# A change to a kernel

A Trainium2 kernel in Tile for eight cores. Each change is traced through the code before it is run; then its result is given, and at the end why.

## The inputs

From the reference program:

~~~python
kernel_name = 'mk_adaln_ffn_d2_seqx_r4_bd91c2'
~~~

The reference program's inputs, by name, type and shape, before any split over the cores:

~~~text
x: bfloat16 [128, 64, 1024]
cond_128: bfloat16 [128, 128]
fside_S_0: bfloat16 [64]
L0_cond_W0: bfloat16 [128, 128]
L0_cond_b0: bfloat16 [128]
L0_cond_W1: bfloat16 [128, 128]
L0_cond_b1: bfloat16 [128]
L0_cond_W2: bfloat16 [128, 8]
L0_cond_b2: bfloat16 [8]
L0_cond_weight: bfloat16 [8, 64, 64, 1]
L0_cond_bias_k: bfloat16 [8, 64]
L0_ffn_W_base: bfloat16 [1024, 1024]
L0_ffn_b_base: bfloat16 [1024]
L0_ffn_W_gate: bfloat16 [8, 1024]
L0_ffn_W_thr: bfloat16 [1, 1024]
L0_ffn_b_thr: bfloat16 [1]
L0_ffn_A: bfloat16 [8, 16, 1024]
L0_ffn_B: bfloat16 [8, 1024, 16]
L1_cond_weight: bfloat16 [64, 16, 9]
L1_cond_c_weight: bfloat16 [64, 128]
L1_ffn_gate_w: bfloat16 [8, 1024]
L1_ffn_base_w: bfloat16 [1024, 1024]
L1_ffn_base_b: bfloat16 [1024]
L1_ffn_lora_A: bfloat16 [8, 16, 1024]
L1_ffn_lora_B: bfloat16 [8, 1024, 16]
~~~

## The kernel

This version passes the check below.

~~~python
from contextlib import ExitStack
from concourse import bass, mybir
from concourse.libnrt import (
    PhysicalAddress,
    get_dma_mask_from_physical,
    logical_to_physical_core_id,
)
from concourse.masks import make_identity
ALU = mybir.AluOpType
ACTF = mybir.ActivationFunctionType
AX = mybir.AxisListType
BF = mybir.dt.bfloat16
F32 = mybir.dt.float32
U32 = mybir.dt.uint32
ET = mybir.EngineType
SHARD8 = ("core_a", "core_b", "hbm")
NT = 8
def input_shard_spec():
    return {
        "x": (SHARD8, None, None),
        "cond_128": (SHARD8, None),
        "L0_ffn_W_base": (SHARD8, None),
        "L1_ffn_base_w": (SHARD8, None),
    }
def _bc(ap, axis, n):
    ap = ap.unsqueeze(axis)
    shape = list(ap.shape)
    shape[axis] = n
    return ap.to_broadcast(shape)
def _rows(ap):
    return ap.rearrange("(m c) d -> c m d", c=16)
def kernel(tc, ins, outs):
    nc = tc.nc
    x, out = ins["x"], outs[0]
    xf = x[:, :, :].rearrange("b s d -> (b s) d")
    of = out[:, :, :].rearrange("b s d -> (b s) d")
    recv = nc.dram_tensor("recv_rows", [8, NT // 2, 128, 1024], BF)
    cdram = nc.dram_tensor("ctxrows", [16, 64], F32)
    pdram = nc.dram_tensor("toep", [16, 24 * 64], BF)
    with (
        tc.sbuf_pool(name="const", bufs=1) as cp,
        tc.sbuf_pool(name="work", bufs=2) as wp,
        tc.psum_pool(name="pacc", bufs=4) as pacc,
        tc.psum_pool(name="pye", bufs=2) as pye,
        tc.psum_pool(name="pg", bufs=2) as pg,
        ExitStack() as es,
    ):
        w1T = [cp.tile([128, 8, 512], BF, name=f"w1T{i}") for i in range(2)]
        w0T = [cp.tile([128, 8, 512], BF, name=f"w0T{h}") for h in range(2)]
        land = [
            (t, lo, lo + 512, cp.tile([128, 7, 512], BF, name=f"land{t}_{lo}"))
            for t in range(NT // 2, NT)
            for lo in (0, 512)
        ]
        cc = es.enter_context(
            tc.collective(
                replica_groups=[list(range(8))],
                shared_outs=[recv[:, :, :, :], *(w[:] for w in w0T + w1T)] + [buf[:] for *_, buf in land],
                sems=NT + 10,
            )
        )
        def ps_acc(dt=F32):
            return pacc.tile([128, 512 if dt == F32 else 1024], dt, name="acc", tag="acc")
        def ps_ye(dt=F32):
            return pye.tile([128, 512 if dt == F32 else 1024], dt, name="ye", tag="ye")
        def ps_g(dt=F32):
            return pg.tile([128, 512 if dt == F32 else 1024], dt, name="g", tag="g")
        es.enter_context(
            tc.manual_schedule(engines={ET.PE, ET.DVE, ET.Activation, ET.Pool, ET.SP})
        )
        emb = cp.tile([16, 128], BF, name="emb")
        xt = [None] * NT
        cW0 = cp.tile([128, 128], BF, name="cW0")
        cW1 = cp.tile([128, 128], BF, name="cW1")
        cW2 = cp.tile([128, 8], BF, name="cW2")
        cb0 = cp.tile([128, 1], BF, name="cb0")
        cb1 = cp.tile([128, 1], BF, name="cb1")
        cb2 = cp.tile([128, 8], BF, name="cb2")
        kw = cp.tile([64, 8, 64], BF, name="kw")
        kb = cp.tile([8, 64], BF, name="kb")
        w0n = cp.tile([128, 1024], BF, name="w0n")
        a0n = cp.tile([128, 1024], BF, name="a0n")
        a1n = cp.tile([128, 1024], BF, name="a1n")
        g0n = cp.tile([9, 1024], BF, name="g0n")
        bthr = cp.tile([128, 1], BF, name="bthr")
        b0n = cp.tile([128, 8, 8, 16], BF, name="b0n")
        b1n = cp.tile([128, 8, 8, 16], BF, name="b1n")
        pt = cp.tile([16, 24, 64], BF, name="pt")
        brow = cp.tile([1, 1024], BF, name="brow")
        bb1 = cp.tile([128, 1024], BF, name="bb1")
        ctx = cp.tile([128, 16, 64], F32, name="ctx")
        w1n = cp.tile([128, 1024], BF, name="w1n")
        g1n = cp.tile([8, 1024], BF, name="g1n")
        cvw = cp.tile([64, 16, 9], BF, name="cvw")
        ctw = cp.tile([64, 128], BF, name="ctw")
        fsb = cp.tile([16, 64], BF, name="fsb")
        ones = cp.tile([128, 128], BF, name="ones")
        dum = cp.tile([128, 2], F32, name="dum")
        ident = cp.tile([128, 128], BF, name="ident")
        iota = cp.tile([128, 8], F32, name="iota")
        mask = cp.tile([128, 2], F32, name="mask")
        nbthr = cp.tile([128, 1], F32, name="nbthr")
        xc = [cp.tile([128, 8, 130], BF, name=f"xc{i}") for i in range(3)]
        def load_x(t):
            xt[t] = wp.tile([128, 1024], BF, name="xt", bufs=6)
            nc.sync.dma_start(out=xt[t][:], in_=_rows(xf[t * 128 : (t + 1) * 128, :]))
        def load_b(bn, name):
            nc.sync.dma_start(
                out=bn[:].rearrange("j e q r -> j e (q r)"),
                in_=ins[name][:, :, :].rearrange("e (j q) r -> j e (q r)", q=8),
            )
        nc.vector.memset(dum[:], 0.0)
        nc.vector.memset(ones[:], 1.0)
        nc.vector.memset(pt[:], 0.0)
        make_identity(nc, ident[:])
        nc.scalar.activation(dum[:, 0:1], dum[:, 0:1], ACTF.Gelu)
        nc.sync.dma_start(out=emb[:], in_=ins["cond_128"][:, :])
        nc.sync.dma_start(out=cW0[:], in_=ins["L0_cond_W0"][:, :])
        nc.sync.dma_start(out=cb0[:], in_=ins["L0_cond_b0"][:].unsqueeze(1))
        nc.sync.dma_start(out=cW1[:], in_=ins["L0_cond_W1"][:, :])
        nc.sync.dma_start(
            out=kw[:], in_=ins["L0_cond_weight"][:, :, :, :].rearrange("k o i u -> o k (i u)")
        )
        nc.sync.dma_start(out=cW2[:], in_=ins["L0_cond_W2"][:, :])
        nc.gpsimd.dma_start(out=cb1[:], in_=ins["L0_cond_b1"][:].unsqueeze(1))
        nc.gpsimd.dma_start(out=cb2[:], in_=ins["L0_cond_b2"][:].partition_broadcast(128))
        nc.gpsimd.dma_start(out=kb[:], in_=ins["L0_cond_bias_k"][:, :])
        nc.gpsimd.dma_start(out=ctw[:], in_=ins["L1_cond_c_weight"][:, :])
        nc.gpsimd.dma_start(out=fsb[:], in_=ins["fside_S_0"][:].partition_broadcast(16))
        nc.gpsimd.dma_start(out=bthr[:], in_=ins["L0_ffn_b_thr"][:].partition_broadcast(128))
        nc.sync.dma_start(
            out=w0n[:], in_=ins["L0_ffn_W_base"][:, :].rearrange("(j r) d -> r j d", r=8)
        )
        load_x(0)
        nc.sync.dma_start(out=a0n[:], in_=ins["L0_ffn_A"][:, :, :].rearrange("e r d -> (e r) d"))
        nc.sync.dma_start(out=g0n[0:8, :], in_=ins["L0_ffn_W_gate"][:, :])
        nc.sync.dma_start(out=g0n[8:9, :], in_=ins["L0_ffn_W_thr"][:, :])
        nc.sync.dma_start(out=w1n[:], in_=ins["L1_ffn_base_w"][:, :])
        nc.sync.dma_start(out=brow[0:1, :], in_=ins["L0_ffn_b_base"][:].unsqueeze(0))
        nc.sync.dma_start(out=cvw[:], in_=ins["L1_cond_weight"][:, :, :])
        load_x(1)
        nc.gpsimd.iota(
            iota[:], pattern=[[1, 8]], base=0, channel_multiplier=0,
            allow_small_or_imprecise_dtypes=True,
        )
        for b in xc:
            nc.gpsimd.memset(b[0:64, :, 0:1], 0.0)
            nc.gpsimd.memset(b[64:128, :, 128:129], 0.0)
        def warm(n):
            p = ps_acc()
            for i in range(n):
                nc.tensor.matmul(p[:, 0:128], ones[:], ones[:], start=True, stop=True)
        warm(14)
        nc.vector.tensor_reduce(
            mask[:], ident[:].rearrange("p (c b g) -> p b c g", c=16, b=2), AX.XY, ALU.add
        )
        embT = cp.tile([128, 16], BF, name="embT")
        p = ps_g(BF)
        nc.tensor.transpose(p[:, 0:16], emb[:], ident[0:16, 0:16])
        nc.vector.tensor_copy(embT[:], p[:, 0:16])
        warm(5)
        h1 = cp.tile([128, 16], BF, name="h1")
        p = ps_g()
        nc.tensor.matmul(p[:, 0:16], cW0[:], embT[:], start=True, stop=True)
        nc.scalar.activation(h1[:], p[:, 0:16], ACTF.Gelu, bias=cb0[:])
        warm(6)
        h2 = cp.tile([128, 16], BF, name="h2")
        h2b = cp.tile([128, NT, 16, 2, 4], BF, name="h2b")
        p = ps_g()
        nc.tensor.matmul(p[:, 0:16], cW1[:], h1[:], start=True, stop=True)
        nc.scalar.activation(
            h2b[:, 0, :, :, :], _bc(_bc(p[:, 0:2], 1, 16), 3, 4), ACTF.Gelu, bias=cb1[:]
        )
        nc.scalar.activation(h2[:], p[:, 0:16], ACTF.Gelu, bias=cb1[:])
        nc.scalar.activation(dum[:, 1:2], h2[:, 0:1], ACTF.Exp)
        kwd = cp.tile([64, 8, 16, 2, 4], BF, name="kwd")
        for b in range(2):
            nc.vector.tensor_copy(kwd[:, :, :, b, :], kw[:].rearrange("o k (g c) -> o k c g", c=16))
        warm(8)
        kwT = cp.tile([128, 8, 64], F32, name="kwT")
        h2v = h2[:].rearrange("p (t b) -> p t b", b=2)
        lg = cp.tile([128, NT, 8], F32, name="lg")
        att = cp.tile([128, NT, 8], F32, name="att")
        mx = cp.tile([128, NT], F32, name="mx")
        sm = cp.tile([128, NT], F32, name="sm")
        mr = cp.tile([128, NT, 2], F32, name="mr")
        def att_logits(t0, t1, p):
            for t in range(t0, t1):
                nc.tensor.matmul(
                    p[:, t * 8 : (t + 1) * 8],
                    h2b[:, t, :, :, :].rearrange("p c b g -> p (c b g)"),
                    cW2[:], start=True, stop=True,
                )
            nc.vector.tensor_tensor(
                lg[:, t0:t1, :], p[:, t0 * 8 : t1 * 8].rearrange("p (t k) -> p t k", k=8),
                _bc(cb2[:], 1, t1 - t0), ALU.add,
            )
        att_logits(0, 1, ps_g())
        pk = ps_ye(BF)
        for k in range(8):
            nc.tensor.transpose(
                pk[:, k * 64 : (k + 1) * 64],
                kwd[:, k, :, :, :].rearrange("p c b g -> p (c b g)"),
                ident[0:64, 0:64],
            )
        nc.vector.reduce_max(mx[:, 0:1], lg[:, 0, :], AX.X, negate=True)
        nc.scalar.activation(
            att[:, 0, :], lg[:, 0, :], ACTF.Exp, bias=mx[:, 0:1], accum_out=sm[:, 0:1]
        )
        nc.vector.tensor_copy(
            kwT[:].rearrange("p k (c g) -> p k c g", c=16),
            pk[:, 0:512].rearrange("p (k g c) -> p k c g", k=8, g=4),
        )
        def att_scale(t0, t1):
            nc.vector.reciprocal(sm[:, t0:t1], sm[:, t0:t1])
            nc.vector.tensor_tensor(
                mr[:, t0:t1, :], _bc(mask[:], 1, t1 - t0), _bc(sm[:, t0:t1], 2, 2), ALU.mult
            )
        kbT = cp.tile([128, 8], F32, name="kbT")
        def aggregate(t, scale=None):
            prod = wp.tile([128, 8, 64], F32, name="prod", bufs=1)
            nc.vector.tensor_tensor(prod[:], kwT[:], _bc(att[:, t, :], 2, 64), ALU.mult)
            if scale:
                scale()
            pb = small("pb", 8)
            nc.vector.tensor_tensor(pb[:], att[:, t, :], kbT[:], ALU.mult)
            agw, agb = small("agw", 64), small("agb")
            nc.vector.tensor_reduce(agw[:], prod[:].rearrange("p k o -> p o k"), AX.X, ALU.add)
            nc.vector.tensor_reduce(agb[:], pb[:], AX.X, ALU.add)
            bd = wp.tile([128, 128], BF, name="bd")
            nc.vector.tensor_tensor(
                bd[:].rearrange("p (c b g) -> p c b g", c=16, b=2),
                _bc(agw[:].rearrange("p (c g) -> p c g", c=16), 2, 2),
                _bc(_bc(mr[:, t, :], 1, 16), 3, 4),
                ALU.mult,
            )
            dg = wp.tile([128, 128], BF, name="dg")
            nc.vector.tensor_scalar(dg[:], ident[:], agb[:], sm[:, t : t + 1], ALU.mult, ALU.mult)
            return bd, dg
        def small(name, n=1, dt=F32):
            return wp.tile([128, n], dt, name=name)
        def cond(t, bd, dg):
            yT = wp.tile([128, 8, 128], BF, name="yT")
            ps = []
            for h in range(2):
                p = ps_ye()
                for k in range(4):
                    kk = h * 4 + k
                    nc.tensor.matmul(
                        p[:, k * 128 : (k + 1) * 128],
                        xt[t][:, kk * 128 : (kk + 1) * 128], bd[:], start=True, stop=True,
                    )
                ps.append(p)
            pgb = ps_g()
            nc.tensor.matmul(pgb[:, 0:128], ones[:], dg[:], start=True, stop=True)
            agbc = wp.tile([128, 128], BF, name="agbc")
            nc.scalar.copy(agbc[:], pgb[:, 0:128])
            for h, p in enumerate(ps):
                nc.vector.tensor_tensor(
                    yT[:, h * 4 : h * 4 + 4, :], p[:].rearrange("p (k n) -> p k n", k=4),
                    _bc(agbc[:], 1, 4), ALU.add,
                )
            return yT
        def residual0(t):
            xb = wp.tile([128, 1024], F32, name="xb")
            nc.gpsimd.tensor_tensor(xb[:], xt[t][:], bb0[:], ALU.add)
            return xb
        def gate_pass(yT, ag, n):
            p = ps_g()
            for k in range(8):
                nc.tensor.matmul(
                    p[:, 0:n], yT[:, k, :], ag[:, k, 0:n], start=(k == 0), stop=(k == 7)
                )
            return p
        def weighted(p, scale, w):
            hw = wp.tile([128, 8, 16], BF, name="hw")
            nc.vector.scalar_tensor_tensor(
                hw[:], p[:, 0:128].rearrange("p (e r) -> p e r", e=8), scale[:], _bc(w[:], 2, 16),
                ALU.mult, ALU.mult,
            )
            return hw
        def transposed(hw):
            pt_ = ps_g(BF)
            nc.tensor.transpose(pt_[:, 0:128], hw[:].rearrange("p e r -> p (e r)"), ident[:])
            hwT = wp.tile([128, 128], BF, name="hwT")
            nc.scalar.copy(hwT[:], pt_[:, 0:128])
            return hwT
        def gate0_top(p):
            z = small("z")
            nc.scalar.activation(z[:], p[:, 136:137], ACTF.Exp, bias=nbthr[:], scale=-1.0)
            nm = small("nm")
            nc.vector.reduce_max(nm[:], p[:, 128:136], AX.X, negate=True)
            e, s = small("e", 8), small("s")
            nc.scalar.activation(e[:], p[:, 128:136], ACTF.Exp, bias=nm[:], accum_out=s[:])
            nc.vector.tensor_scalar(z[:], z[:], 1.0, None, ALU.add)
            nc.vector.reciprocal(z[:], z[:])
            return p, z, e, s
        def gate0_rest(p, z, e, s):
            nc.vector.tensor_scalar(z[:], z[:], s[:], 0.125, ALU.mult, ALU.mult)
            u, ws = small("u", 8), small("ws")
            nc.vector.tensor_scalar(u[:], e[:], z[:], 0.0, ALU.subtract, ALU.max)
            nc.vector.reduce_sum(ws[:], u[:], AX.X)
            nc.vector.scalar_tensor_tensor(ws[:], ws[:], 0.0, ws[:], ALU.is_equal, ALU.add)
            nc.vector.reciprocal(ws[:], ws[:])
            return weighted(p, ws, u)
        def gate1_top(p):
            m8, i8 = small("m8", 8), small("i8", 8, U32)
            nc.vector.max(m8[:], p[:, 128:136])
            d = small("d")
            nc.vector.tensor_tensor(d[:], m8[:, 1:2], m8[:, 0:1], ALU.subtract)
            ee = small("ee")
            nc.scalar.activation(ee[:], d[:], ACTF.Exp)
            nc.vector.max_index(i8[:], m8[:], p[:, 128:136])
            fi = small("fi", 2)
            nc.vector.tensor_copy(fi[:], i8[:, 0:2])
            one, two = small("one", 8), small("two", 8)
            nc.vector.tensor_scalar(one[:], iota[:], fi[:, 0:1], 2.0, ALU.is_equal, ALU.mult)
            nc.vector.tensor_scalar(two[:], iota[:], fi[:, 1:2], 2.0, ALU.is_equal, ALU.mult)
            return p, ee, one, two
        def gate1_rest(p, ee, one, two):
            d = small("d2")
            nc.vector.tensor_scalar(d[:], ee[:], 1.0, None, ALU.add)
            w = small("w1", 8)
            nc.vector.scalar_tensor_tensor(w[:], two[:], ee[:], one[:], ALU.mult, ALU.add)
            nc.vector.reciprocal(d[:], d[:])
            return weighted(p, d, w)
        def base(yT, rhs, h, middle=None, at=4, more=()):
            p = ps_acc()
            for k in range(8):
                for m, i in ((middle, at), *more):
                    if k == i and m:
                        m()
                nc.tensor.matmul(p[:], yT[:, k, :], rhs(k, h), start=(k == 0), stop=False)
            return p
        def rhs0(k, h):
            return w0T[h][:, :, k * 64 : (k + 1) * 64].rearrange("p b (r j) -> p r b j", r=4)
        def rhs1(k, h):
            kk = k % 4
            return w1T[k // 4][:, h * 4 : h * 4 + 4, kk * 128 : (kk + 1) * 128]
        def lora(p, hwT, bt, h):
            nc.tensor.matmul(p[:], hwT[:], bt[:, h * 512 : (h + 1) * 512], start=False, stop=True)
        def evac0(h, p, x1, xb):
            xbv = xb[:].rearrange("p (j r) -> p r j", r=8)
            nc.vector.tensor_tensor(
                x1[:, h * 4 : h * 4 + 4, :], p[:].rearrange("p (r j) -> p r j", r=4),
                xbv[:, h * 4 : h * 4 + 4, :], ALU.add,
            )
        def shuffle(t, h, x1):
            X = xc[t % 3]
            for r in range(4 * h, 4 * h + 4):
                lo = 0 if r < 4 else 1
                q = 4 + r if r < 4 else r - 4
                (nc.sync if h else nc.gpsimd).dma_start(
                    out=X[q * 16 : q * 16 + 16, :, lo : lo + 128], in_=x1[:, r, :]
                )
        def residual1(x1):
            x1b = wp.tile([128, 8, 128], F32, name="x1b", bufs=3)
            nc.gpsimd.tensor_tensor(
                x1b[:], x1[:], bb1[:].rearrange("p (j r) -> p r j", r=8), ALU.add
            )
            return x1b
        def conv(t):
            X = xc[t % 3]
            y1 = wp.tile([128, 8, 128], BF, name="y1")
            for b in range(2):
                p = ps_ye()
                for g in range(4):
                    for i in range(2):
                        nc.tensor.matmul(
                            p[:, g * 128 : (g + 1) * 128],
                            X[:, b * 4 + g, i : i + 128],
                            tz[i][:, :, g * 16 : (g + 1) * 16],
                            start=(i == 0), stop=(i == 1),
                        )
                nc.vector.tensor_tensor(
                    y1[:].rearrange("p r (o b g) -> p b g r o", b=2, g=4)[:, b],
                    p[:].rearrange("p (g r o) -> p g r o", g=4, r=8),
                    _bc(ctx[:, 2 * t + b, :].rearrange("p (g o) -> p g o", g=4), 2, 8),
                    ALU.add,
                )
            return y1
        def evac1(p, o, x1b, lo, hi):
            xv = x1b[:].rearrange("p r j -> p j r")
            nc.vector.tensor_tensor(
                o[:, lo:hi].rearrange("p (j r) -> p j r", r=8),
                p[:, 0 : hi - lo].rearrange("p (j r) -> p j r", r=8),
                xv[:, lo // 8 : hi // 8, :], ALU.add,
            )
        done = cc.sems[NT + 9]
        counts = {}
        def send(o, lo, hi, place, sem, first=False, own=False):
            for arm in tc.SwitchCoreId([ET.Pool], n=256):
                r = arm.logical % 8
                if r == 0:
                    if first:
                        cc.wait_entry_barrier(synchronizes=[recv[:, :, :, :]])
                    cc.wait_inc(sem, 4 * 8 + 3 * 16, acquire=[place(0)])
                    continue
                dst = logical_to_physical_core_id(arm.logical - r, arm.node_id_4, trn_type="TRN2")
                pa = PhysicalAddress.from_phys(dst, node_id=arm.node_id_4)
                mask = get_dma_mask_from_physical(arm.pa.phys, dst)
                counts[arm.logical] = bin(mask).count("1")
                cc.remote_dma(
                    place(r), o[:, lo:hi], remote_sem=sem,
                    pid=pa.pnc, routing_id=pa.rid, dma_engine_mask=mask,
                    **(dict(local_sem=done) if own else {}),
                )
        def in_dram(t):
            return lambda r: _rows(recv[r, t, :, :]) if r else recv[1:8, t, :, :]
        def in_sbuf(buf):
            return lambda r: buf[:, r - 1, :] if r else buf[:]
        ofr = of.rearrange("(r n) d -> r n d", r=8)
        def on_rank0(engine):
            return (a for a in tc.SwitchCoreId([engine], n=256) if a.logical % 8 == 0)
        def store_own(t, o, lo, hi):
            for _ in on_rank0(ET.SP):
                nc.sync.dma_start(out=_rows(ofr[0, t * 128 : (t + 1) * 128, lo:hi]), in_=o[:, lo:hi])
        def store_dram(t):
            for _ in on_rank0(ET.SP):
                for r in range(1, 8):
                    nc.sync.dma_start(out=ofr[r, t * 128 : (t + 1) * 128, :], in_=recv[r, t, :, :])
        def store_sbuf(place, engine, queue, ranks):
            t, lo, hi, buf = place
            for _ in on_rank0(engine):
                for r in ranks:
                    queue.dma_start(
                        out=_rows(ofr[r, t * 128 : (t + 1) * 128, lo:hi]), in_=buf[:, r - 1, :]
                    )
        def gate_weights(an, gn, ng, name, perm, copy, pool=ps_g):
            ag = cp.tile([128, 8, 144], BF, name=name)
            if perm:
                asrc = an[:].rearrange("p (j r) -> p r j", r=8)
                gsrc = gn[:].rearrange("p (j r) -> p r j", r=8)
                blk = lambda s, k: s[:, 7 - k, :]
            else:
                asrc, gsrc = an[:], gn[:]
                blk = lambda s, k: s[:, k * 128 : (k + 1) * 128]
            p = pool(BF)
            for k in range(8):
                nc.tensor.transpose(p[:, k * 128 : (k + 1) * 128], blk(asrc, k), ident[:])
            copy(ag[:, :, 0:128], p[:].rearrange("p (k j) -> p k j", k=8))
            p = pool(BF)
            for k in range(8):
                nc.tensor.transpose(p[:, k * 16 : k * 16 + ng], blk(gsrc, k), ident[0:ng, 0:ng])
            copy(
                ag[:, :, 128 : 128 + ng],
                p[:, 0:128].rearrange("p (k j) -> p k j", k=8)[:, :, 0:ng],
            )
            return ag
        def lora_permute(bn):
            bq = wp.tile([128, 8, 8, 16], BF, name="bq")
            nc.gpsimd.tensor_copy(bq[:], bn[:].rearrange("j e q r -> j q e r"))
            return bq
        def lora_b(bq, name, natural, copy, pool=ps_ye):
            bt = cp.tile([128, 1024], BF, name=name)
            p = pool(BF)
            for q in range(8):
                nc.tensor.transpose(
                    p[:, q * 128 : (q + 1) * 128], bq[:, q, :, :].rearrange("p e r -> p (e r)"), ident[:]
                )
            if natural:
                copy(bt[:].rearrange("p (j q) -> p q j", q=8), p[:].rearrange("p (q j) -> p q j", q=8))
            else:
                copy(bt[:], p[:])
            return bt
        act, dve = nc.scalar.copy, nc.vector.tensor_copy
        local = cc.sems[NT + 6]
        def spread(dst, src, sem):
            cc.remote_dma_broadcast_einops(
                dst[:], src, remote_sem=cc.sems[sem], repeat="R p c -> S p R c", local_sem=local
            )
            cc.wait_inc(cc.sems[sem], 16, acquire=[dst[:]])
        kbd = cp.tile([8, 16, 2, 4], BF, name="kbd")
        for b in range(2):
            nc.gpsimd.tensor_copy(kbd[:, :, b, :], kb[:].rearrange("k (g c) -> k c g", c=16))
        w0mine = cp.tile([128, 2, 512], BF, name="w0mine")
        p = ps_acc(BF)
        for k in range(8):
            nc.tensor.transpose(
                p[:, k * 128 : (k + 1) * 128], w0n[:, k * 128 : (k + 1) * 128], ident[:]
            )
        for h, copy in enumerate((dve, act)):
            copy(
                w0mine[:, h, :].rearrange("p (k c) -> p k c", k=8),
                p[:].rearrange("p (k h c) -> p h k c", k=8, h=2)[:, h],
            )
        for h in range(2):
            spread(w0T[h], w0mine[:, h, :], NT + 2 + h)
        for b in range(2):
            nc.gpsimd.tensor_copy(h2b[:, 1:NT, :, b, :], _bc(_bc(h2v[:, 1:NT, b], 2, 16), 3, 4))
        p = ps_ye(BF)
        nc.tensor.transpose(p[:, 0:8], kbd[:].rearrange("p c b g -> p (c b g)"), ident[0:8, 0:8])
        def first_scale():
            nc.vector.reciprocal(sm[:, 0:1], sm[:, 0:1])
            nc.vector.tensor_copy(kbT[:], p[:, 0:8])
            nc.vector.tensor_tensor(mr[:, 0, :], mask[:], _bc(sm[:, 0], 1, 2), ALU.mult)
        bd, dg = aggregate(0, first_scale)
        warm(6)
        ag0 = gate_weights(a0n, g0n, 9, "ag0", False, act)
        att_logits(1, NT, ps_acc())
        l, a = lg[:, 1:NT, :], att[:, 1:NT, :]
        nc.vector.tensor_reduce(mx[:, 1:NT], l, AX.X, ALU.max)
        nc.vector.tensor_tensor(l, l, _bc(mx[:, 1:NT], 2, 8), ALU.subtract)
        yT = cond(0, bd, dg)
        nc.scalar.activation(a, l, ACTF.Exp)
        p = ps_g(BF)
        nc.tensor.transpose(p[:, 0:64], ctw[:], ident[0:64, 0:64])
        ctT = cp.tile([128, 64], BF, name="ctT")
        act(ctT[:], p[:, 0:64])
        cs = cp.tile([16, 64], F32, name="cs")
        p = ps_g(BF)
        for k in range(9):
            nc.tensor.transpose(p[0:16, k * 64 : (k + 1) * 64], cvw[:, :, k], ident[0:64, 0:64])
        nc.scalar.copy(pt[:, 7:16, :], p[0:16, 0:576].rearrange("p (k o) -> p k o", k=9))
        nc.sync.dma_start(out=pdram[:, :], in_=pt[:].rearrange("p k o -> p (k o)"))
        load_b(b0n, "L0_ffn_B")
        load_x(2)
        nc.sync.dma_start(out=a1n[:], in_=ins["L1_ffn_lora_A"][:, :, :].rearrange("e r d -> (e r) d"))
        nc.sync.dma_start(out=g1n[:], in_=ins["L1_ffn_gate_w"][:, :])
        load_b(b1n, "L1_ffn_lora_B")
        tz = [cp.tile([128, 8, 64], BF, name=f"tz{i}") for i in range(2)]
        for i in range(2):
            win = pdram[:, i * 512 : i * 512 + 512]
            nc.sync.dma_start(
                out=tz[i][:].rearrange("p k o -> p (k o)"),
                in_=bass.AP(win.tensor, win.offset, [[64, 8], [24 * 64, 16], [1, 512]]),
            )
        p = ps_g()
        nc.tensor.matmul(p[0:16, 0:64], embT[:], ctT[:], start=True, stop=True)
        act(cs[:], p[0:16, 0:64])
        nc.gpsimd.tensor_tensor(cs[:], cs[:], fsb[:], ALU.add)
        nc.gpsimd.dma_start(out=cdram[:, :], in_=cs[:])
        cflat = cdram[:, :].rearrange("b o -> (b o)")
        nc.sync.dma_start(out=ctx[:].rearrange("p b o -> p (b o)"), in_=cflat.partition_broadcast(128))
        bb0 = cp.tile([128, 1024], BF, name="bb0")
        for h in range(2):
            p = ps_acc()
            nc.tensor.matmul(
                p[:], ones[0:1, :], brow[:, h * 512 : (h + 1) * 512], start=True, stop=True
            )
            nc.scalar.copy(bb0[:, h * 512 : (h + 1) * 512], p[:])
        w1mine = cp.tile([128, 1024], BF, name="w1mine")
        p = ps_ye(BF)
        w1r = w1n[:].rearrange("p (j r) -> p r j", r=8)
        for k in range(8):
            nc.tensor.transpose(p[:, k * 128 : (k + 1) * 128], w1r[:, 7 - k, :], ident[:])
        act(w1mine[:], p[:])
        nc.vector.tensor_scalar(nbthr[:], bthr[:], -1.0, None, ALU.mult)
        xb = residual0(0)
        g = gate_pass(yT, ag0, 137)
        pa0 = base(yT, rhs0, 0)
        nc.vector.tensor_reduce(sm[:, 1:NT], a, AX.X, ALU.add)
        att_scale(1, NT)
        bd, dg = aggregate(1)
        top0 = gate0_top(g)
        yT_next = cond(1, bd, dg)
        hw = gate0_rest(*top0)
        bq0 = lora_permute(b0n)
        spread(w1T[0], w1mine[:, 0:512], NT)
        bq1 = lora_permute(b1n)
        bd, dg = aggregate(2)
        pa1 = base(yT, rhs0, 1)
        yT = yT_next
        ready = (pa0, pa1, xb)
        places = list(land)
        sems = [cc.sems[i] for i in range(NT + 9) if i not in (NT, NT + 2, NT + 3, NT + 4, NT + 6)]
        x1b, y1, top1 = {}, {}, {}
        def layer0_end(t, pa, hwT, xb, h, x1):
            lora(pa, hwT, bt0, h)
            evac0(h, pa, x1, xb)
            shuffle(t, h, x1)
        steps = [(1, None)] + [(t, t - 2) for t in range(2, NT)] + [(None, NT - 2), (None, NT - 1)]
        hw1, outs_of = {}, {}
        def second_gate(u):
            top = gate1_top(gate_pass(y1[u], ag1, 136))
            return lambda: hw1.__setitem__(u, gate1_rest(*top))
        def finish(h, q, u, o, hwT, after=None):
            place = places.pop(0)
            lo, hi = place[1:3]
            lora(q, hwT, bt1, h)
            evac1(q, o, x1b[u], lo, hi)
            send(o, lo, hi, in_sbuf(place[3]), sems.pop(0), own=u >= NT - 2)
            def stores():
                store_own(u, o, lo, hi)
                if u > NT // 2:
                    store_sbuf(place, ET.SP, nc.sync, range(1, 4))
                    store_sbuf(place, ET.Pool, nc.gpsimd, range(4, 8))
            stores() if after is None else after.append(stores)
        for n, (t, u) in enumerate(steps):
            box, rest = [], None
            ahead = u is not None and NT // 2 <= u < NT - 1
            split = u == NT // 2 + 1
            if u is not None and 1 <= u <= NT // 2:
                store_dram(u - 1)
            elif u == NT // 2 + 1:
                for i in range(2):
                    store_sbuf(land[i], ET.SP, nc.sync, range(1, 4))
            if t is not None:
                g = gate_pass(yT, ag0, 137)
                if t != 2:
                    xb = residual0(t)
                if split:
                    store_sbuf(land[0], ET.Pool, nc.gpsimd, range(4, 8))
                if n == 0:
                    bt0 = lora_b(bq0, "bt0", False, lambda dst, src: nc.scalar.mul(dst, src, 2.0))
                    hwT = transposed(hw)
                hw = gate0_rest(*gate0_top(g))
                if split:
                    o = outs_of[u] = wp.tile([128, 1024], BF, name="o")
                    q0 = base(y1[u], rhs1, 0, lambda: box.append(transposed(hw1[u])), 6)
                pa = [base(yT, rhs0, 0)]
                if split:
                    hwT5 = box.pop()
                    after = []
                    finish(0, q0, u, o, hwT5, after)
                    store_sbuf(land[1], ET.Pool, nc.gpsimd, range(4, 8))
            if n == 0:
                x1 = wp.tile([128, 8, 128], BF, name="x1")
                pa0, pa1, xb0 = ready
                layer0_end(0, pa0, hwT, xb0, 0, x1)
                layer0_end(0, pa1, hwT, xb0, 1, x1)
                load_x(3)
                nc.sync.dma_start(out=bb1[:], in_=ins["L1_ffn_base_b"][:].partition_broadcast(128))
                x1_first = x1
                ag1 = gate_weights(a1n, g1n, 8, "ag1", True, act, ps_ye)
            if u is not None and u not in y1:
                y1[u] = conv(u)
            if t is not None:
                def halfway():
                    box.append(transposed(hw))
                    if n == 0:
                        box.append(cond(t + 1, bd, dg))
                pa.append(base(yT, rhs0, 1, halfway))
                if u is not None and u not in hw1:
                    rest = second_gate(u)
                x1 = wp.tile([128, 8, 128], BF, name="x1")
                layer0_end(t, pa[0], box[0], xb, 0, x1)
                lora(pa[1], box[0], bt0, 1)
                if rest:
                    rest()
                evac0(1, pa[1], x1, xb)
                shuffle(t, 1, x1)
                if n == 0:
                    spread(w1T[1], w1mine[:, 512:1024], NT + 4)
                    xb = residual0(2)
                    x1b[0] = residual1(x1_first)
                else:
                    x1b[t] = residual1(x1)
                if split:
                    for store in after:
                        store()
                if n == 1:
                    x1b[1] = residual1(x1_second)
                x1_second = x1
                if t + 1 < NT:
                    yT = cond(t + 1, bd, dg) if n else box[1]
            elif u not in hw1:
                second_gate(u)()
            if t is not None:
                if 4 < t + 3 < NT:
                    load_x(t + 3)
                if t + 2 < NT:
                    bd, dg = aggregate(t + 2)
            if n == 0:
                load_x(4)
                bt1 = lora_b(bq1, "bt1", True, act, ps_acc)
                continue
            if n == 1:
                cc.wait_inc(
                    local, 4 * nc.gpsimd.remote_dma_broadcast_local_sem_inc,
                    acquire_for_writing=[w0mine[:], w1mine[:]], block_collective=True,
                )
            last = u == NT - 1
            middle = lambda: box.append(transposed(hw1[u]))
            if not split:
                o = outs_of[u] = wp.tile([128, 1024], BF, name="o")
                q0 = base(y1[u], rhs1, 0)
            if u < NT // 2:
                q1 = base(y1[u], rhs1, 1, middle)
                hwT1 = box[-1]
                for h, q in enumerate((q0, q1)):
                    lora(q, hwT1, bt1, h)
                    evac1(q, o, x1b[u], h * 512, h * 512 + 512)
                send(o, 0, 1024, in_dram(u), sems.pop(0), first=(u == 0))
                store_own(u, o, 0, 1024)
                continue
            if last:
                q1 = base(
                    y1[u], rhs1, 1, middle, 1, [(lambda: finish(0, q0, u, o, box[-1]), 3)]
                )
                finish(1, q1, u, o, box[-1])
                continue
            if split:
                box = [hwT5]
            else:
                middle()
            def halfway():
                if not split:
                    finish(0, q0, u, o, box[-1])
                y1[u + 1] = conv(u + 1)
            q1 = base(y1[u], rhs1, 1, halfway, 0 if split else 4)
            finish(1, q1, u, o, box[-1])
            second_gate(u + 1)()
        for arm in tc.SwitchCoreId([ET.Pool], n=256):
            if arm.logical % 8:
                cc.wait_inc(
                    done, 4 * counts[arm.logical], block_collective=True,
                    acquire_for_writing=[outs_of[NT - 2][:], outs_of[NT - 1][:]],
                )
~~~

## The check

Each version is built for the chip and then run in the instruction-level simulator with its race detector on. The run must end, and the outputs must be finite and agree with the reference within bounds. A version can fail by a data race, a semaphore race, a deadlock, NaN or inf, wrong values, a read of memory that it has not written, or a refusal by the build. The simulator fills memory that was never written with NaN and refuses most reads of bytes that still belong to an earlier tile. Tile gives a tile its slot at its first write; tiles of one tag take their slots in the order in which the code first writes them, while other ready work may be reordered; a deadlock over slots is found when the kernel is built.

## Change 1, to the kernel above

~~~diff
--- before.py
+++ after.py
@@ -14,6 +14,7 @@
 U32 = mybir.dt.uint32
 ET = mybir.EngineType
 SHARD8 = ("core_a", "core_b", "hbm")
+GROUPS = ((1, 2, 3), (4, 5), (6, 7))
 NT = 8
 def input_shard_spec():
     return {
@@ -48,15 +49,20 @@
         w1T = [cp.tile([128, 8, 512], BF, name=f"w1T{i}") for i in range(2)]
         w0T = [cp.tile([128, 8, 512], BF, name=f"w0T{h}") for h in range(2)]
         land = [
-            (t, lo, lo + 512, cp.tile([128, 7, 512], BF, name=f"land{t}_{lo}"))
+            (t, lo, lo + 512, [
+                (ranks, cp.tile([128, len(ranks), 512], BF, name=f"land{t}_{lo}_{ranks[0]}"))
+                for ranks in GROUPS
+            ])
             for t in range(NT // 2, NT)
             for lo in (0, 512)
         ]
         cc = es.enter_context(
             tc.collective(
                 replica_groups=[list(range(8))],
-                shared_outs=[recv[:, :, :, :], *(w[:] for w in w0T + w1T)] + [buf[:] for *_, buf in land],
-                sems=NT + 10,
+                shared_outs=[recv[:, :, :, :], *(w[:] for w in w0T + w1T)] + [
+                    buf[:] for *_, parts in land for _, buf in parts
+                ],
+                sems=NT + 10 + NT * len(GROUPS) - NT,
             )
         )
         def ps_acc(dt=F32):
@@ -388,27 +394,38 @@
             )
         done = cc.sems[NT + 9]
         counts = {}
-        def send(o, lo, hi, place, sem, first=False, own=False):
+        def engines(src, dst):
+            mask = get_dma_mask_from_physical(src, dst)
+            return mask, bin(mask).count("1")
+        def send(o, lo, hi, parts, first=False, own=False):
             for arm in tc.SwitchCoreId([ET.Pool], n=256):
                 r = arm.logical % 8
+                phys = lambda k: logical_to_physical_core_id(
+                    arm.logical - r + k, arm.node_id_4, trn_type="TRN2"
+                )
                 if r == 0:
                     if first:
                         cc.wait_entry_barrier(synchronizes=[recv[:, :, :, :]])
-                    cc.wait_inc(sem, 4 * 8 + 3 * 16, acquire=[place(0)])
+                    for ranks, sem, _, whole in parts:
+                        inc = sum(engines(phys(k), arm.pa.phys)[1] for k in ranks)
+                        cc.wait_inc(sem, inc, acquire=[whole])
                     continue
-                dst = logical_to_physical_core_id(arm.logical - r, arm.node_id_4, trn_type="TRN2")
+                dst = phys(0)
                 pa = PhysicalAddress.from_phys(dst, node_id=arm.node_id_4)
-                mask = get_dma_mask_from_physical(arm.pa.phys, dst)
-                counts[arm.logical] = bin(mask).count("1")
+                mask, counts[arm.logical] = engines(arm.pa.phys, dst)
+                ((sem, place),) = [(e, p(r)) for ranks, e, p, _ in parts if r in ranks]
                 cc.remote_dma(
-                    place(r), o[:, lo:hi], remote_sem=sem,
+                    place, o[:, lo:hi], remote_sem=sem,
                     pid=pa.pnc, routing_id=pa.rid, dma_engine_mask=mask,
                     **(dict(local_sem=done) if own else {}),
                 )
         def in_dram(t):
-            return lambda r: _rows(recv[r, t, :, :]) if r else recv[1:8, t, :, :]
-        def in_sbuf(buf):
-            return lambda r: buf[:, r - 1, :] if r else buf[:]
+            return [(range(1, 8), sems.pop(0), lambda r: _rows(recv[r, t, :, :]), recv[1:8, t, :, :])]
+        def in_sbuf(parts):
+            return [
+                (ranks, sems.pop(0), lambda r, k=ranks[0], buf=buf: buf[:, r - k, :], buf[:])
+                for ranks, buf in parts
+            ]
         ofr = of.rearrange("(r n) d -> r n d", r=8)
         def on_rank0(engine):
             return (a for a in tc.SwitchCoreId([engine], n=256) if a.logical % 8 == 0)
@@ -420,11 +437,12 @@
                 for r in range(1, 8):
                     nc.sync.dma_start(out=ofr[r, t * 128 : (t + 1) * 128, :], in_=recv[r, t, :, :])
         def store_sbuf(place, engine, queue, ranks):
-            t, lo, hi, buf = place
+            t, lo, hi, parts = place
+            src = {r: buf[:, r - rs[0], :] for rs, buf in parts for r in rs}
             for _ in on_rank0(engine):
                 for r in ranks:
                     queue.dma_start(
-                        out=_rows(ofr[r, t * 128 : (t + 1) * 128, lo:hi]), in_=buf[:, r - 1, :]
+                        out=_rows(ofr[r, t * 128 : (t + 1) * 128, lo:hi]), in_=src[r]
                     )
         def gate_weights(an, gn, ng, name, perm, copy, pool=ps_g):
             ag = cp.tile([128, 8, 144], BF, name=name)
@@ -563,7 +581,9 @@
         yT = yT_next
         ready = (pa0, pa1, xb)
         places = list(land)
-        sems = [cc.sems[i] for i in range(NT + 9) if i not in (NT, NT + 2, NT + 3, NT + 4, NT + 6)]
+        sems = [
+            s for i, s in enumerate(cc.sems) if i not in (NT, NT + 2, NT + 3, NT + 4, NT + 6, NT + 9)
+        ]
         x1b, y1, top1 = {}, {}, {}
         def layer0_end(t, pa, hwT, xb, h, x1):
             lora(pa, hwT, bt0, h)
@@ -579,7 +599,7 @@
             lo, hi = place[1:3]
             lora(q, hwT, bt1, h)
             evac1(q, o, x1b[u], lo, hi)
-            send(o, lo, hi, in_sbuf(place[3]), sems.pop(0), own=u >= NT - 2)
+            send(o, lo, hi, in_sbuf(place[3]), own=u >= NT - 2)
             def stores():
                 store_own(u, o, lo, hi)
                 if u > NT // 2:
@@ -681,24 +701,24 @@
                 for h, q in enumerate((q0, q1)):
                     lora(q, hwT1, bt1, h)
                     evac1(q, o, x1b[u], h * 512, h * 512 + 512)
-                send(o, 0, 1024, in_dram(u), sems.pop(0), first=(u == 0))
+                send(o, 0, 1024, in_dram(u), first=(u == 0))
                 store_own(u, o, 0, 1024)
                 continue
             if last:
                 q1 = base(
-                    y1[u], rhs1, 1, middle, 1, [(lambda: finish(0, q0, u, o, box[-1]), 3)]
+                    y1[u], rhs1, 1, middle, 0, [(lambda: finish(0, q0, u, o, box[-1]), 2)]
                 )
                 finish(1, q1, u, o, box[-1])
                 continue
+            following = lambda: y1.__setitem__(u + 1, conv(u + 1))
             if split:
                 box = [hwT5]
+                q1 = base(y1[u], rhs1, 1, following, 0)
             else:
                 middle()
-            def halfway():
-                if not split:
-                    finish(0, q0, u, o, box[-1])
-                y1[u + 1] = conv(u + 1)
-            q1 = base(y1[u], rhs1, 1, halfway, 0 if split else 4)
+                q1 = base(
+                    y1[u], rhs1, 1, lambda: finish(0, q0, u, o, box[-1]), 2, [(following, 4)]
+                )
             finish(1, q1, u, o, box[-1])
             second_gate(u + 1)()
         for arm in tc.SwitchCoreId([ET.Pool], n=256):
~~~

### Trace

1. The diff, hunk by hunk.
   - `GROUPS = ((1, 2, 3), (4, 5), (6, 7))` is added.
   - Each `land` entry becomes a list of three tiles, `[128, 3, 512]`, `[128, 2, 512]`, `[128, 2, 512]` in BF. `shared_outs` lists all of them, and the semaphore count becomes `NT + 10 + NT * len(GROUPS) - NT`.
   - `send` takes `parts`. Rank 0 waits once per part on a computed count, and a sender picks its own part. `in_dram` and `in_sbuf` now pop the semaphores.
   - `store_sbuf` reads through a dictionary `src`.
   - `sems` is built from `enumerate(cc.sems)` without six indices.
   - `finish` and the DRAM send drop their semaphore argument.
   - In the last step `middle` moves from k=1 to k=0 and `finish(0)` from k=3 to k=2. For u = 4 and 6, `finish(0)` moves from k=4 to k=2, with `conv(u + 1)` left at k=4. For u = 5 `conv(6)` stays at k=0.

2. Space. An old land buffer held 7·512·2 = 7168 bytes per partition. The new three hold 3072 + 2048 + 2048 = 7168. There is no growth, and all three sizes are multiples of 32. The names `land4_0_1`, `land4_0_4`, `land4_0_6`, `land4_512_1` and so on are distinct, so no two tiles share a tag in the `bufs=1` pool.

3. Semaphore supply. `sems=` gives 8 + 10 + 24 − 8 = 34, indices 0 to 33. Those taken elsewhere are 8 and 12 (`w1T`), 10 and 11 (`w0T`), 14 (`local`) and 17 (`done`). Does the new list leave out `done`? The old list stopped at `range(NT + 9)`, so 17 was out; the new one names `NT + 9`. 34 − 6 = 28 remain. Demand is 4 DRAM sends at one each plus 8 SBUF sends at three each, 4 + 24 = 28. The list is used up exactly, and no semaphore serves two sends. The Trainium skill gives 256 semaphores per NeuronCore, of which some are reserved, so 34 is not large in itself.

4. When the pops happen. `in_sbuf(parts)` is evaluated once, as an argument of `send`, before the arm loop, so all arms see the same three semaphores. `sems` is assigned in `kernel` before the first call of `finish` or `send`, so the closure finds it. First trip: u=0 takes index 0. u=1, 2, 3 take 1, 2, 3. u=4 half 0 takes 4, 5, 6 and half 1 takes 7, 9, 13. The last half takes 31, 32, 33.

5. Slices. `lambda r, k=ranks[0], buf=buf: buf[:, r - k, :]` binds k and buf per part. Ranks 1, 2, 3 give slots 0, 1, 2; ranks 4, 5 give 0, 1; ranks 6, 7 give 0, 1. Each is in bounds, shape `[128, 512]`, matching `o[:, lo:hi]`. `((sem, place),) = [...]` needs exactly one match, and every r from 1 to 7 lies in exactly one group, or in `range(1, 8)` for DRAM. The DRAM destination remains `_rows(recv[r, t, :, :])` with source `o[:, 0:1024]`.

6. Wait counts: can a wait pass early or never? The old wait was `4 * 8 + 3 * 16` = 80 over seven senders. The new one is `sum(engines(phys(k), arm.pa.phys)[1] for k in ranks)`.
   - On rank 0, r is 0, so `phys(k)` is the physical core of logical + k. Sender k uses `engines(arm.pa.phys, dst)` with `dst = phys(0)` = the physical core of logical − k.
   - Source and destination are the same pair in the same order, so the popcounts agree. That holds whichever ranks have 8 and whichever 16.
   - The DRAM sum runs over all seven ranks, which the old constant puts at 80. If ranks 1 to 3 are the 16-engine ones, the three parts would be 48, 16 and 16, also 80.
   - Is a remote increment one per engine in the mask? The old constant is made of 8s and 16s, and the `done` wait of `4 * counts[...]` uses the popcount for the local side. The reading is consistent.

7. Closures in `send`. `phys` is a lambda over `arm` and `r`, but it is called only within its own iteration. `mask` in `engines` and in `send` is local, so the tile `mask` is untouched. `counts[arm.logical]` is still set for every sender, so the final wait on `done` for four `own` sends (u = 6 and 7, two halves each) keeps its 4 · count.

8. Readers of the landed data. `src = {r: buf[:, r - rs[0], :] ...}` uses the same offsets as the writer. For each part rank 0 executes `cc.wait_inc(sem, inc, acquire=[whole])` with `whole = buf[:]`, so all three tiles are acquired before any store traced later. Could a store read a part whose wait is missing? `range(1, 4)` reads the first tile; `range(4, 8)` reads the second and third. The early stores for `land[0]` and `land[1]` come in the step u=5, after both sends of u=4. Each read follows an acquire of the very tile it reads.

9. Can three waits in series lock Pool? Rank 0's Pool waits on peers, while peers wait for none of these counts on rank 0. Senders issue in the same program order as rank 0 waits. A peer of the third group needs no earlier group's wait to pass. No cycle arises.

10. The schedule at u=4 (t=6) and u=6 (t None). `middle()` runs before `base`, so `box[-1]` is hwT of u. Inside `base`, k=2 runs `lora(q0)`, `evac1` and `send`; k=4 runs `conv(u + 1)`. `q0` got all eight matmuls earlier and is closed by `lora` with `stop=True`. `q1` is another `acc` tile in another bank, so its open group does not suffer from the first matmul of `lora` or of `conv`, which write `acc` and `ye` banks. The evacuation reads q0's bank while the PE writes q1's: different tiles, different banks. `finish(1)` follows after k=7, and `places.pop(0)` still takes half 0 before half 1.

11. u=5. `box = [hwT5]`, and `following` at k=0 runs `conv(6)`, as the old `halfway` did under `split`. `following` reads u only in its own iteration. `second_gate(6)` then reads `y1[6]`, written.

12. u=7. At k=0 `middle` appends the transposed tile ahead of q1's first matmul; at k=2 `finish(0, ...)` reads `box[-1]`, now filled. Would the earlier `middle` upset slots? Its PSUM tile is tag `g`, q1 is tag `acc`, and the order within each tag is as before. `hw1[7]` was filled by `second_gate(7)()` at the end of u=6. Two matmuls separate transpose and lora, as before; the ScalarE copy between them is a tracked dependency, so a short gap costs only time.

13. Slots around the earlier `finish(0)`. Tag `o` is first written by `evac1` half 0, one per u, in the same order. `hwT` and `acc` order is unchanged. On DVE `evac1` still precedes conv's additions, and neither waits on the other.

14. Weighing. The riskiest new access is the store from the per-group landing tiles under a computed count. It closes with `inc = sum(engines(phys(k), arm.pa.phys)[1] for k in ranks)` together with `acquire=[whole]`. What is left is builder behaviour not printed, such as a limit on shared tensors or collective semaphores. The forecast is a pass.

Verdict before the run: it passes the check (chance of passing: 88 in 100).

### Result

The version passed the check.

## Why change 1 passed

A near version deadlocked:

~~~text
concourse.bass_interp.DeadlockException: Deadlock detected!
 Core 2 deadlocked waiting for Sem97 (barrier_Pool_Activation_PE_DVE_SP_release), sem=0 is_ge 1 in instruction I-45708
 Core 2 deadlocked waiting for Sem97 (barrier_Pool_Activation_PE_DVE_SP_release), sem=0 is_ge 1 in instruction I-45710
~~~

From that version to this one:

~~~diff
--- before.py
+++ after.py
@@ -397,5 +397,5 @@
         def engines(src, dst):
             mask = get_dma_mask_from_physical(src, dst)
-            return mask, 4 * bin(mask).count("1")
+            return mask, bin(mask).count("1")
         def send(o, lo, hi, parts, first=False, own=False):
             for arm in tc.SwitchCoreId([ET.Pool], n=256):
~~~

The place most easily broken is the count each part announces. The old `4 * 8 + 3 * 16` covered seven senders on one semaphore; now each part announces `inc = sum(engines(phys(k), arm.pa.phys)[1] for k in ranks)`. What keeps it right is `return mask, bin(mask).count("1")`, called with the same source and destination as the sender's own mask, so the announced total equals what the senders' engines add.

The near version returned `4 * bin(mask).count("1")`. Each part on rank 0 then announced four times what arrives. The same value feeds `counts[arm.logical]`, so the senders' final wait asked for `4 * counts[arm.logical]`, sixteen times one send's engines, while the four `own` sends supply four times. That wait has `block_collective=True`, so it stands on Pool. Every announced count is also waited for at the end of a Tile kernel.

The message shows core 2 waiting for `barrier_Pool_Activation_PE_DVE_SP_release` at 0. Likely core 2 is a sender whose Pool never passed the `done` wait, so the barrier was not released; the message does not name the unmet semaphore. The rule, that an announced count must equal what is sent, comes from the code and from those two waits, the blocking one on Pool and the one at the kernel's end.

On a chip. No chip run of this version is shown, and a pass in the simulator leaves that open.

The trace in hindsight. The forecast was right. Step 6 decided it, with step 7 for `done`.

Step 8 is false in "rank 0 executes `cc.wait_inc(sem, inc, acquire=[whole])`": without `block_collective` it executes nothing, and rank 0's later accesses to the acquired buffer wait, as does the kernel's end. Step 9 is false in taking the three declarations for waits in series on Pool: they hold no engine, and rank 0's Pool waits for these counts where it later stores an acquired part. Its finding of no cycle stands.

The sums recount: 7168 bytes, 34 semaphores, 28 left and 28 used, 80 increments. Step 6 inferred one remote increment per engine from constants; the pass bears it out, and the deadlock fits it without naming the unmet semaphore. The pass also settles step 14's doubt about unseen builder limits.

To carry over. When a collective wait's constant becomes a computed count split over several semaphores, recount each part's senders and engines against its announced total, and follow the same helper's value into the senders' local-completion wait.
